# Two gated cross-attention layers with feed-forward blocks, in split single precision

A Trainium2 kernel in raw Bass, and a series of changes to it. Each change is traced through the code, then its result is given.

The kernel runs two attention layers, `attn0` and `attn1`, and their feed-forward parts; many matmul operands are split into a rounded high part and a low remainder and multiplied by `mm3`. `attn0` loops over the eight key-value heads, and for each one TensorE projects queries, keys and values, transposes the queries and keys through two PSUM banks `tbank`, and works through eight units of one query head and one batch entry. The list `order` numbers the transposed tiles of a turn; TensorE raises `pe_t`, ScalarE writes the high part and raises `t_hi`, VectorE writes the low part and raises `t_lo`, and the position in `order` fixes the count that each waits for. `ffn0` streams weight chunks through three staging slots, and at its end projects the second layer's queries, which the sync queue stores to `S.q_dram` and stacks into `S.qS` for `attn1`. Within each `nc.Block()` the engines are ordered by semaphore counts, with thresholds that grow by a fixed number per turn in the loops.

## The inputs

The reference program's inputs, by name, type and shape:

~~~text
x: float32 [2, 256, 512]
ctx_4096: float32 [2, 512, 512]
g_xattn: float32 [2]
g_ffn: float32 [2]
L0_xattn_Wq: float32 [512, 4096]
L0_xattn_Wk: float32 [512, 1024]
L0_xattn_Wv: float32 [512, 1024]
L0_xattn_Wo: float32 [4096, 512]
L0_xattn_q_norm_w: float32 [128]
L0_xattn_k_norm_w: float32 [128]
L0_ffn_gate_w: float32 [512, 8]
L0_ffn_up_w: float32 [512, 1024]
L0_ffn_down_w: float32 [1024, 512]
L0_ffn_fc1_w: float32 [512, 256]
L0_ffn_fc2_w: float32 [256, 512]
L0_ffn_expert_w: float32 [256, 256]
L0_ffn_ln_gamma: float32 [512]
L0_ffn_ln_beta: float32 [512]
L1_xattn_Wq: float32 [512, 512]
L1_xattn_Wk: float32 [512, 128]
L1_xattn_Wv: float32 [512, 128]
L1_xattn_Wo: float32 [512, 512]
L1_ffn_w_gate: float32 [256, 512]
L1_ffn_s_wgate: float32 [256]
L1_ffn_w_up: float32 [256, 512]
L1_ffn_s_wup: float32 [256]
L1_ffn_w_down: float32 [512, 256]
L1_ffn_s_wdown: float32 [512]
L1_ffn_inv_gate: float32 [512]
L1_ffn_inv_up: float32 [512]
L1_ffn_inv_inter: float32 [256]
~~~

## The kernel

This version passes the check below. Parts that the changes do not touch are left out, as marked.

~~~python
from contextlib import ExitStack
import concourse.bass as bass
from concourse import mybir
fp32 = mybir.dt.float32
f32r = mybir.dt.float32r
bf16 = mybir.dt.bfloat16
ALU = mybir.AluOpType
ACT = mybir.ActivationFunctionType
AX = mybir.AxisListType
P = 128
B, SQ, SC, HID = 2, 256, 512, 512
ROWS = B * SQ
RT = ROWS // P
KT = HID // P
HEADS, KVH, D0 = 32, 8, 128
GRP = HEADS // KVH
SKV = SC + SQ
KVT = SKV // P
NKT = B * KVT
LATENT_TILES = [b * KVT + SC // P + i for b in range(B) for i in range(SQ // P)]
CTX_TILES = [b * KVT + i for b in range(B) for i in range(SC // P)]
D1 = HID // HEADS
# ... lines 23 to 25 left out
RMS_EPS, LN_EPS, QMAX = 1e-6, 1e-5, 127.0
ROUND = 12582912.0
def f32(ap):
    return ap.bitcast(fp32)
class Shared:
    pass
def layernorm_stats(dve, x, stats, mv, done, base=0):
# ... lines 33 to 35 left out
    for t in range(RT):
        dve.bn_aggr(mv[:, t, :], stats[:, t, :]).then_inc(done, 1)
def rsqrt_rows(pool, out, var, add, half, step, base=0):
    pool.tensor_scalar(out, var, add, None, ALU.add).then_inc(step, 1)
    pool.wait_ge(step, base + 1)
    pool.tensor_tensor(out, out, half, ALU.pow).then_inc(step, 1)
def mm3(pe, out, a, b, start, stop):
# ... lines 43 to 45 left out
def attn0(nc, S, ctx, A):
# ... lines 47 to 57 left out
    const_done, stats_done, rstd_step = sem("const_done"), sem("stats_done"), sem("rstd_step")
    xn_done, tr_done, hi_done, lo_done, wq_hi = sem("xn_done"), sem("tr_done"), sem("hi_done"), sem("lo_done"), sem("wq_hi")
    ctx_hi, ctx_lo, tanh_done, wqk_step = sem("ctx_hi"), sem("ctx_lo"), sem("tanh_done"), sem("wqk_step")
    vH, vL = sb("vH", [P, NKT, D0], f32r), sb("vL", [P, NKT, D0], f32r)
    qTH, qTL = sb("qTH", [P, GRP, ROWS], f32r), sb("qTL", [P, GRP, ROWS], f32r)
    kTH, kTL = sb("kTH", [P, NKT * P], f32r), sb("kTL", [P, NKT * P], f32r)
    NP, NPT = 4, 4
    probs_mem = sb("probs", [P, NP * SKV], fp32)
    probs = probs_mem[:].rearrange("p (n k) -> p n k", n=NP)
    k_rows = probs_mem[:, 0:NKT * D0].rearrange("p (t d) -> p t d", d=D0)
    sq = probs_mem[:, NKT * D0:NKT * D0 + 3 * 512].rearrange("p (s h d) -> p s h d", s=3, d=D0)
    ptH, ptL = sb("ptH", [P, NPT, 512], f32r), sb("ptL", [P, NPT, 512], f32r)
    oTH, oTL = sb("oTH", [P, GRP, ROWS], f32r), sb("oTL", [P, GRP, ROWS], f32r)
    o_norm = sb("o_norm", [P, ROWS], fp32)
    ss, rn = sb("sumsq", [P, 40], fp32), sb("rnorm", [P, 40], fp32)
    negmax, rsum = sb("negmax", [P, 16], fp32), sb("rsum", [P, 16], fp32)
    ps = S.psum_in(ctx)
    score = [ps(f"score{i}", [P, 1024], fp32) for i in range(2)]
    tbank = [ps(f"tbank{i}", [P, 512], fp32) for i in range(2)]
    obank = [ps(f"obank{i}", [P, 512], fp32) for i in range(2)]
    pbank = [score[i // 2][:, (i % 2) * 512:(i % 2 + 1) * 512] for i in range(4)]
    U, CH = 2 * GRP, 3
    order = [("q", 0), ("k", 0), ("k", 1), ("k", 2)]
    for u in range(U):
        if u % 2 == 0 and u // 2 + 1 < GRP:
            order.append(("q", u // 2 + 1))
        if u % 2 == 1 and u >= 3:
            order.append(("r", (u - 3) // 2))
        order += [("p", CH * u + j) for j in range(CH)]
    order.append(("r", GRP - 1))
    at = {name: i for i, name in enumerate(order)}
    TC = len(order)
    NS, NKV = 2, NKT // 2
    wq_split, wkv_split, wo_split = S.wq_split, sem("wkv_split"), sem("wo_split")
    pe_q, act_q, pe_kv, act_kv, v_lo = sem("pe_q"), sem("act_q"), sem("pe_kv"), sem("act_kv"), sem("v_lo")
    NIT = RT + NKV
    ss_done, rn_done, normed = sem("ss_done"), sem("rn_done"), sem("normed")
    Q_NORMED, K_NORMED = RT, [RT + 2 * i + 2 for i in range(3)]
    pe_t, t_hi, t_lo = sem("pe_t"), sem("t_hi"), sem("t_lo")
    pe_s, s_max, s_exp, r_inv = sem("pe_s"), sem("s_max"), sem("s_exp"), sem("r_inv")
    pe_pv, o_hi, o_lo = sem("pe_pv"), sem("o_hi"), sem("o_lo")
    pe_wo, x_add = sem("pe_wo"), sem("x_add")
    LAST = KVH - 1
    def turns(eng, turn, last):
        with eng.Fori(0, LAST) as g:
            turn(g)
        last()
    with nc.Block() as block:
        @block.sync
        def _(sp):
            sp.dma_start(S.X[:], A.x.rearrange("b (t p) d -> p (b t) d", p=P)).then_inc(x_in, 16)
            S.load_wq(sp, 0)
            for b in range(B):
                sp.dma_start(ctx_stage[:, :, b * SC:(b + 1) * SC],
                             A.ctxT[b].rearrange("(t p) n -> p t n", p=P)).then_inc(ctx_in[b], 16)
            S.load_wkv(sp, 0)
            def turn(g):
                sp.wait_ge(wq_split, NS * g + NS)
                S.load_wo(sp, g)
                sp.wait_ge(wo_split, NS * g + NS)
                S.load_wq(sp, g + 1)
                sp.wait_ge(wkv_split, NS * g + NS)
                S.load_wkv(sp, g + 1)
            def last():
                sp.wait_ge(wq_split, NS * LAST + NS)
                S.load_wo(sp, LAST)
                sp.wait_ge(wkv_split, NS * LAST + NS)
                sp.dma_start(S.wkv_stage[:], A.wkv1.rearrange("(t p) n -> p t n", p=P)).then_inc(S.wkv1_in, 16)
            turns(sp, turn, last)
        @block.gpsimd
        def _(pool):
            def split(hi, lo, stage, arrived, g, done):
                pool.wait_ge(arrived, 16 * g + 16)
                zero = S.zero[:].unsqueeze(1).to_broadcast(list(stage.shape))
                pool.tensor_tensor(hi, stage, zero, ALU.add).then_inc(done, 1)
                pool.wait_ge(done, NS * g + 1)
                pool.tensor_tensor(lo, stage, f32(hi), ALU.subtract).then_inc(done, 1)
            def split_wq(g):
                split(wqH[:], wqL[:], S.wqo_stage[:], S.wq_in, g, wq_split)
            def split_wkv(g):
                split(wkvH[:], wkvL[:], S.wkv_stage[:], S.wkv_in, g, wkv_split)
            def split_wo(g):
                split(woH[:], woL[:], S.wqo_stage[:], S.wo_in, g, wo_split)
            def rsqrt_items(g):
                for it in range(NIT):
                    n = GRP if it < RT else 2
                    pool.wait_ge(ss_done, 2 * (NIT * g + it) + 2)
                    pool.tensor_tensor(rn[:, GRP * it:GRP * it + n], ss[:, GRP * it:GRP * it + n],
                                       S.neg_half[:, 0:n], ALU.pow).then_inc(rn_done, 1)
            def o_lo_part(g, h):
                pool.wait_ge(o_hi, GRP * g + h + 1)
                pool.tensor_tensor(oTL[:, h, :], o_norm[:], f32(oTH[:, h, :]), ALU.subtract).then_inc(o_lo, 1)
            pool.memset(S.ident[:], 0.0).then_inc(const_done, 1)
            pool.memset(S.neg_half[:], -0.5).then_inc(const_done, 1)
            pool.memset(S.zero[:], 0.0).then_inc(const_done, 1)
            pool.wait_ge(const_done, 3)
            pool.affine_select(out=S.ident[:], in_=S.ident[:], compare_op=ALU.not_equal, fill=1.0, base=0,
                               pattern=[[-1, P]], channel_multiplier=1).then_inc(const_done, 1)
            pool.wait_ge(stats_done, 2 * RT)
            rsqrt_rows(pool, rstd[:], mv[:, :, 1], LN_EPS, S.neg_half[:, 0:RT], rstd_step)
            for k in range(KT):
                pool.wait_ge(wq_hi, k + 1)
                i = pool.tensor_tensor(wqL[:, k, :], S.wqo_stage[:, k, :], f32(wqH[:, k, :]), ALU.subtract)
            i.then_inc(wq_split, 2)
            pool.wait_ge(wkv_split, 1)
            pool.tensor_tensor(wkvL[:], S.wkv_stage[:], f32(wkvH[:]), ALU.subtract).then_inc(wkv_split, 1)
            rsqrt_items(0)
            def turn(g):
                o_lo_part(g, 0)
                split_wo(g)
                o_lo_part(g, 1)
                pool.wait_ge(pe_q, RT * g + RT)
                split_wq(g + 1)
                pool.wait_ge(pe_kv, NKV * g + NKV)
                split_wkv(g + 1)
                for h in range(2, GRP):
                    o_lo_part(g, h)
                rsqrt_items(g + 1)
            def last():
                o_lo_part(LAST, 0)
                split_wo(LAST)
                o_lo_part(LAST, 1)
                pool.wait_ge(pe_kv, NKV * LAST + NKV)
                split(wkvH[:], wkvL[:], S.wkv_stage[:], S.wkv1_in, 0, S.wkv1_split)
                for h in range(2, GRP):
                    o_lo_part(LAST, h)
            turns(pool, turn, last)
        @block.scalar
        def _(act):
# ... lines 187 to 190 left out
            def split_inputs():
                act.wait_ge(S.wq_in, 16)
                for k in range(KT):
                    act.activation(wqH[:, k, :], S.wqo_stage[:, k, :], ACT.Copy).then_inc(wq_hi, 1)
                for t, tile in enumerate(LATENT_TILES):
                    act.wait_ge(tr_done, t + 1)
                    act.activation(S.kvH[:, :, tile * P:(tile + 1) * P],
                                   tbank[t % 2][:].rearrange("p (k n) -> p k n", k=KT), ACT.Copy).then_inc(hi_done, 1)
                for i, tile in enumerate(CTX_TILES):
                    act.wait_ge(ctx_in[i // (SC // P)], 16)
                    act.activation(S.kvH[:, :, tile * P:(tile + 1) * P], ctx_stage[:, :, i * P:(i + 1) * P],
                                   ACT.Copy).then_inc(ctx_hi, 1)
                act.wait_ge(S.wkv_in, 16)
                act.activation(wkvH[:], S.wkv_stage[:], ACT.Copy).then_inc(wkv_split, 1)
                act.wait_ge(small_in, 64)
                act.activation(S.tanh_g[:], gates[:], ACT.Tanh).then_inc(tanh_done, 1)
                act.wait_ge(wqk_step, 2)
            def evac_q(g, t):
                act.wait_ge(pe_q, RT * g + t + 1)
                act.activation(q_rows[:, t, :], pbank[t], ACT.Copy)
                if t == 3:
# ... lines 212 to 218 left out
                act.activation(k_rows[:, 2 * c:2 * c + 2, :], kv[:, :, 0:D0], ACT.Copy)
                act.wait_ge(ss_done, 2 * (NIT * g + RT + c - 3) + 2)
                act.activation(sq[:, (RT + c) % 3, 0:2], kv[:, :, 0:D0], ACT.Square).then_inc(act_kv, 1)
            def hi(g, name, out, scale=1.0):
                c = at[name]
                act.wait_ge(pe_t, TC * g + c + 1)
                act.activation(out, tbank[c % 2][:], ACT.Copy, scale=scale).then_inc(t_hi, 1)
            def hi_q(g, h):
                hi(g, ("q", h), qTH[:, h, :], scale=S.wqk[:])
            def hi_k(g, i):
                hi(g, ("k", i), kTH[:, 512 * i:512 * (i + 1)])
            def hi_p(g, c):
                if c >= NPT:
                    act.wait_ge(pe_pv, 24 * g + c - NPT + 1)
                hi(g, ("p", c), ptH[:, c % NPT, :])
            def factors(g, h):
                if h:
                    act.wait_ge(o_lo, GRP * g + h)
                hi(g, ("r", h), o_norm[:])
            def hi_o(g, h):
                act.wait_ge(t_lo, TC * g + at["r", h] + 1)
                act.activation(oTH[:, h, :], o_norm[:], ACT.Copy).then_inc(o_hi, 1)
            def exp(g, m):
                act.wait_ge(s_max, 16 * g + m + 1)
                if m >= NP:
                    act.wait_ge(pe_t, TC * g + at["p", CH * (m // 2 - 1) - 1] + 1)
                act.activation(probs[:, m % NP, :], score[m % 2][:, 0:SKV], ACT.Exp, bias=negmax[:, m:m + 1],
                               accum_out=rsum[:, m:m + 1]).then_inc(s_exp, 1)
# ... lines 247 to 290 left out
        def _(dve):
# ... lines 292 to 317 left out
            def sum_squares(g, it):
                n, a = item(it)[1], GRP * it
                dve.wait_ge(act_q if it < RT else act_kv,
                            RT * g + it + 1 if it < RT else NKV * g + it - RT + 1)
                dve.tensor_reduce(ss[:, a:a + n], sq[:, it % 3, 0:n], AX.X, ALU.add).then_inc(ss_done, 1)
                dve.wait_ge(ss_done, 2 * (NIT * g + it) + 1)
                dve.tensor_scalar(ss[:, a:a + n], ss[:, a:a + n], 1.0 / D0, RMS_EPS,
                                  ALU.mult, ALU.add).then_inc(ss_done, 1)
            def normalise(g, it):
                (rows, n), a = item(it), GRP * it
                dve.wait_ge(rn_done, NIT * g + it + 1)
                dve.tensor_tensor(rows, rows, rn[:, a:a + n].unsqueeze(2).to_broadcast([P, n, D0]),
                                  ALU.mult).then_inc(normed, 1)
            def v_lo_part(g, c):
                kv = pbank[c % 4].rearrange("p (t n) -> p t n", t=2)
                dve.tensor_tensor(vL[:, 2 * c:2 * c + 2, :], kv[:, :, D0:2 * D0],
                                  f32(vH[:, 2 * c:2 * c + 2, :]), ALU.subtract).then_inc(v_lo, 1)
            def fill_items(g, first):
                for it in range(first, NIT):
# ... lines 337 to 340 left out
                        normalise(g, it - 1)
                normalise(g, NIT - 1)
            def lo(g, name, out, hi, scale=None):
                c = at[name]
                dve.wait_ge(t_hi, TC * g + c + 1)
                if scale is None:
                    i = dve.tensor_tensor(out, tbank[c % 2][:], f32(hi), ALU.subtract)
                else:
                    i = dve.scalar_tensor_tensor(out, tbank[c % 2][:], scale, f32(hi), ALU.mult, ALU.subtract)
                i.then_inc(t_lo, 1)
            def lo_q(g, h):
                lo(g, ("q", h), qTL[:, h, :], qTH[:, h, :], scale=S.wqk[:])
            def lo_k(g, i):
                lo(g, ("k", i), kTL[:, 512 * i:512 * (i + 1)], kTH[:, 512 * i:512 * (i + 1)])
            def maximum(g, m):
# ... lines 356 to 362 left out
            def normalise_o(g, h):
                c = at["r", h]
                dve.wait_ge(t_hi, TC * g + c + 1)
                dve.wait_ge(pe_pv, 24 * g + 2 * CH * (h + 1))
                dve.tensor_tensor(o_norm[:], obank[h % 2][:], o_norm[:], ALU.mult).then_inc(t_lo, 1)
            def attend(g):
                for u in range(U):
# ... lines 370 to 414 left out
        def _(pe):
            def project_q(g, t):
# ... lines 417 to 419 left out
                for k in range(KT):
                    i = mm3(pe, pbank[t], (S.kvH[:, k, cols], S.kvL[:, k, cols]), (wqH[:, k, :], wqL[:, k, :]),
                            k == 0, k == KT - 1)
                i.then_inc(pe_q, 1)
            def project_kv(g):
                pe.wait_ge(wkv_split, NS * g + NS)
# ... lines 426 to 433 left out
                            i = mm3(pe, pbank[c % 4][:, 256 * j:256 * (j + 1)],
                                    (S.kvH[:, k, cols], S.kvL[:, k, cols]), (wkvH[:, k, :], wkvL[:, k, :]),
                                    k == 0, k == KT - 1)
                    i.then_inc(pe_kv, 1)
            def transposes(g, name, ins):
                c = at[name]
                if c >= 2:
                    pe.wait_ge(t_lo, TC * g + c - 1)
                for n, block_in in enumerate(ins):
                    i = pe.transpose(tbank[c % 2][:, n * P:(n + 1) * P], block_in, S.ident[:])
                i.then_inc(pe_t, 1)
            def transpose_k(g, i):
                pe.wait_ge(normed, NIT * g + K_NORMED[i])
                transposes(g, ("k", i), [k_rows[:, 4 * i + n, :] for n in range(4)])
            def transpose_q(g, h):
                if h == 0:
# ... lines 450 to 454 left out
            def scores(g, u):
                h, b = u // 2, u % 2
                if b == 0 and h:
                    pe.wait_ge(t_lo, TC * g + at["q", h] + 1)
                if h == 0:
                    pe.wait_ge(t_lo, TC * g + at["k", 1 + b] + 1)
                for m in (2 * u, 2 * u + 1):
                    if u:
# ... lines 463 to 469 left out
            def transpose_probs(g, u, j):
                if j == 0:
                    pe.wait_ge(s_exp, 16 * g + 2 * u + 2)
                transposes(g, ("p", CH * u + j),
                           [probs[:, (2 * u + qt) % NP, (2 * j + kt) * P:(2 * j + kt + 1) * P]
                            for kt in range(2) for qt in range(2)])
            def times_v(g, u, j):
                h, b, c = u // 2, u % 2, CH * u + j
                if u % 2 == 0 and j == 0 and h >= 2:
                    pe.wait_ge(t_lo, TC * g + at["r", h - 2] + 1)
                pe.wait_ge(t_lo, TC * g + at["p", c] + 1)
                for kt in range(2):
                    key = b * KVT + 2 * j + kt
                    part = slice(kt * 256, (kt + 1) * 256)
                    i = mm3(pe, obank[h % 2][:, b * SQ:(b + 1) * SQ], (vH[:, key, :], vL[:, key, :]),
                            (ptH[:, c % NPT, part], ptL[:, c % NPT, part]), j == 0 and kt == 0, j == CH - 1 and kt == 1)
                i.then_inc(pe_pv, 1)
            def attend(g):
                for u in range(U):
                    if u % 2 == 0 and u // 2 + 1 < GRP:
                        transpose_q(g, u // 2 + 1)
                    if u % 2 == 1 and u >= 3:
                        transpose_factors(g, (u - 3) // 2)
                    if u + 1 < U:
                        scores(g, u + 1)
                    for j in range(CH):
                        transpose_probs(g, u, j)
                        if u:
                            times_v(g, u - 1, j)
            def finish_units(g):
                for j in range(CH):
                    times_v(g, U - 1, j)
                transpose_factors(g, GRP - 1)
            def output(g, t):
                if t == 0:
                    pe.wait_ge(wo_split, NS * g + NS)
                    pe.wait_ge(o_lo, GRP * g + GRP)
                if t >= 2:
                    pe.wait_ge(x_add, RT * g + t - 1)
# ... lines 509 to 550 left out
def ffn0(nc, S, ctx, A):
    sb, sem, ps = S.sb_in(ctx), S.sem_in(ctx), S.psum_in(ctx)
    NI, NL = INT0 // P, LAT // P
    NQ = KT
# ... lines 555 to 588 left out
    CHUNK = 1024
# ... lines 590 to 600 left out
    ready = {name: i + 1 for name, i in number.items()}
    def staged(c):
        t, n = chunks[c][2].shape[1:]
        return slots[c % 3][:, 0:t * n].rearrange("p (t n) -> p t n", t=t)
# ... lines 605 to 614 left out
    tr1_bank = [bank[0], bank[1], bank[6], bank[7]]
    with nc.Block() as block:
        @block.sync
        def _(sp):
            def load(c):
                if c >= 3:
                    sp.wait_ge(w_split, c - 2)
                sp.dma_start(staged(c), chunks[c][1].rearrange("(t p) n -> p t n", p=P)).then_inc(slot_in[c % 3], 16)
            sp.dma_start(gate_stage[:], A.gate_w.rearrange("(t p) n -> p t n", p=P)).then_inc(w_in["gate"], 16)
            for c in range(3):
                load(c)
            sp.dma_start(gamma[:], A.ln_gamma.partition_broadcast(P)).then_inc(w_in["affine"], 16)
            sp.dma_start(beta[:], A.ln_beta.partition_broadcast(P)).then_inc(w_in["affine"], 16)
            for c in range(3, 5):
                load(c)
            for b in range(B):
                sp.wait_ge(k_lo, b + 1)
                for r in range(2):
                    sp.dma_start(S.k_dram[r, :, b * SC:(b + 1) * SC], f32(S.part[b][:, r, :])).then_inc(S.k_out, 16)
            sp.wait_ge(S.k_out, 64)
            sp.wait_ge(k_zeroed, 1)
            for s in range(2):
                S.load_k(sp, s, s)
            for c in range(5, len(chunks)):
                load(c)
            sp.wait_ge(w_split, len(chunks))
            sp.dma_start(S.wqo_stage[:], A.wq1.rearrange("(t p) n -> p t n", p=P)).then_inc(S.wq1_in, 16)
            for b in range(B):
                cols = slice(b * SQ, (b + 1) * SQ)
                for m in range(NQ):
                    sp.wait_ge(q_lo, NQ * b + m + 1)
                    for r in range(2):
                        sp.dma_start(S.q_dram[r, m * P:(m + 1) * P, cols], f32(qpart[:, m, r, :])).then_inc(S.q_out[m], 16)
                    if m == 1:
                        sp.wait_ge(S.q_out[0], 32 * (b + 1))
                        for s in range(2):
                            for n in range(4):
                                heads = S.q_dram[n // 2].rearrange("(h d) n -> d h n", d=D1)
                                sp.dma_start(f32(S.qS[D1 * n:D1 * (n + 1), s, :, cols]),
                                             heads[:, s * GRP:(s + 1) * GRP, cols]
                                             ).then_inc((S.stack_in, S.late_in)[b][s], 16)
        @block.gpsimd
        def _(pool):
            pool.memset(f32(S.kS[64:P, :, :]), 0.0).then_inc(k_zeroed, 1)
            pool.wait_ge(k_zeroed, 1)
            pool.wait_ge(stats_done, 2 * RT)
            rsqrt_rows(pool, rstd[:], mv[:, :, 1], LN_EPS, S.neg_half[:, 0:RT], rstd_step)
            pool.wait_ge(gate_split, 1)
            pool.tensor_tensor(gateL[:], gate_stage[:], f32(gateH[:]), ALU.subtract).then_inc(gate_split, 1)
            for c, (_, _, hi, lo) in enumerate(chunks):
                pool.wait_ge(w_hi, c + 1)
                pool.tensor_tensor(lo, staged(c), f32(hi), ALU.subtract).then_inc(w_split, 1)
            pool.wait_ge(pe_up, NI)
            pool.wait_ge(w_split, len(chunks))
            pool.memset(f32(S.qS[64:P, :, :, :]), 0.0).then_inc(S.q_zeroed, 1)
            pool.wait_ge(S.q_zeroed, 1)
            for t in range(RT):
                for var, out, done, step in ((mv2, rstd2, stats2_done, rstd2_step),
                                             (S.mv1, S.rstd1, stats3_done, S.rstd1_step)):
                    pool.wait_ge(done, 2 * t + 2)
                    rsqrt_rows(pool, out[:, t:t + 1], var[:, t, 1:2], LN_EPS, S.neg_half[:, 0:1], step, 2 * t)
        @block.vector
        def _(dve):
            layernorm_stats(dve, S.X, stats, mv, stats_done)
            dve.wait_ge(rstd_step, 2)
            for t in range(RT):
                dve.tensor_scalar(xn[:, t, :], S.X[:, t, :], mv[:, t, 0:1], rstd[:, t:t + 1],
                                  ALU.subtract, ALU.mult).then_inc(xn_done, 1)
            for b in range(B):
                dve.wait_ge(k_hi, b + 1)
                dve.tensor_tensor(S.part[b][:, 1, :], bank[4 + b][:], f32(S.part[b][:, 0, :]),
                                  ALU.subtract).then_inc(k_lo, 1)
            for t in range(RT):
                dve.wait_ge(xnT_done, t + 1)
                dve.tensor_tensor(xnTL[:, :, t * P:(t + 1) * P], bank[t][:].rearrange("p (k n) -> p k n", k=KT),
                                  f32(xnTH[:, :, t * P:(t + 1) * P]), ALU.subtract).then_inc(xnT_lo, 1)
            for i in range(NL):
                dve.wait_ge(lat_done, i + 1)
                dve.tensor_tensor(latTL[:, i, :], bank[i][:], f32(latTH[:, i, :]), ALU.subtract).then_inc(lat_lo, 1)
            for t in range(RT):
                dve.wait_ge(logits_done, 1)
                dve.max(top[:, t, :], logits[:, t, :]).then_inc(top_done, 1)
            dve.wait_ge(top_done, RT)
            dve.tensor_tensor(route[:], top[:, :, 0], top[:, :, 1], ALU.add).then_inc(route_done, 1)
# ... lines 699 to 713 left out
            def tile_stats(x, stats_t, mv_t, done, base):
                dve.bn_stats(stats_t, x).then_inc(done, 1)
                dve.wait_ge(done, base + 1)
                dve.bn_aggr(mv_t, stats_t).then_inc(done, 1)
            def normalise_1(t):
                dve.wait_ge(S.rstd1_step, 2 * t + 2)
                dve.tensor_scalar(xn1[:, t, :], S.X[:, t, :], S.mv1[:, t, 0:1], S.rstd1[:, t:t + 1],
                                  ALU.subtract, ALU.mult).then_inc(xn1_done, 1)
            for t in range(RT):
                dve.wait_ge(pe_fc2, t + 1)
                dve.wait_ge(y_copied, t + 1)
                dve.scalar_tensor_tensor(y[:, t, :], bank[4 + t][:], route[:, t:t + 1], y[:, t, :],
                                         ALU.mult, ALU.add).then_inc(y_done, 1)
                if t:
                    normalise_1(t - 1)
                dve.wait_ge(y_done, t + 1)
                tile_stats(y[:, t, :], stats2[:, t, :], mv2[:, t, :], stats2_done, 2 * t)
                dve.wait_ge(stats2_done, 2 * t + 2)
                dve.scalar_tensor_tensor(y[:, t, :], y[:, t, :], mv2[:, t, 0:1], gamma[:],
                                         ALU.subtract, ALU.mult).then_inc(affine_step, 1)
                dve.wait_ge(affine_step, 3 * t + 1)
                dve.wait_ge(rstd2_step, 2 * t + 2)
                dve.scalar_tensor_tensor(y[:, t, :], y[:, t, :], rstd2[:, t:t + 1], beta[:],
                                         ALU.mult, ALU.add).then_inc(affine_step, 1)
                dve.wait_ge(affine_step, 3 * t + 2)
                dve.scalar_tensor_tensor(S.X[:, t, :], y[:, t, :], S.tanh_g[:, 2:3], S.X[:, t, :],
                                         ALU.mult, ALU.add).then_inc(affine_step, 1)
                dve.wait_ge(affine_step, 3 * t + 3)
                tile_stats(S.X[:, t, :], stats[:, t, :], S.mv1[:, t, :], stats3_done, 2 * t)
            normalise_1(RT - 1)
            for b in range(B):
                for m in range(NQ):
                    dve.wait_ge(q_hi, NQ * b + m + 1)
                    dve.scalar_tensor_tensor(qpart[:, m, 1, :], qbank[b][m][:, 0:SQ], float(D1) ** -0.5,
                                             f32(qpart[:, m, 0, :]), ALU.mult, ALU.subtract).then_inc(q_lo, 1)
        @block.scalar
        def _(act):
            def hi_part(name):
                c = number[name]
                act.wait_ge(slot_in[c % 3], 16 * (c // 3 + 1))
                act.activation(chunks[c][2], staged(c), ACT.Copy).then_inc(w_hi, 1)
            def copy_k(b):
                act.wait_ge(pe_k, b + 1)
                act.activation(S.part[b][:, 0, :], bank[4 + b][:], ACT.Copy).then_inc(k_hi, 1)
            def copy_vT(b):
                act.wait_ge(pe_v, b + 1)
                act.activation(vT[:, b, :], bank[6 + b][:], ACT.Copy).then_inc(vT_done, 1)
            def copy_xnT(t):
                act.wait_ge(tr_done, t + 1)
                act.activation(xnTH[:, :, t * P:(t + 1) * P], bank[t][:].rearrange("p (k n) -> p k n", k=KT),
                               ACT.Copy).then_inc(xnT_done, 1)
            act.wait_ge(w_in["gate"], 16)
            act.activation(gateH[:], gate_stage[:], ACT.Copy).then_inc(gate_split, 1)
            copy_k(0)
            hi_part("fc1")
# ... lines 769 to 784 left out
            for i in range(NL):
                act.wait_ge(pe_lat, i + 1)
                act.activation(latTH[:, i, :], bank[i][:], ACT.Copy).then_inc(lat_done, 1)
            act.wait_ge(pe_logits, 1)
            act.activation(logits[:].rearrange("p t n -> p (t n)"), bank[3][:, 0:RT * NE], ACT.Copy).then_inc(logits_done, 1)
            def h_hi_part(i):
                act.wait_ge(h_done, i + 1)
                act.activation(hTH[:, i, :], relu[:, i % RT, :], ACT.Copy).then_inc(h_hi, 1)
            for i in range(NI):
                act.wait_ge(pe_up, i + 1)
                if i >= RT:
                    act.wait_ge(h_lo, i - RT + 1)
# ... lines 797 to 799 left out
                if i == 1:
                    for e in range(NL):
                        act.wait_ge(pe_exp, e + 1)
                        act.activation(expTH[:, e, :], bank[6 + e][:], ACT.Copy).then_inc(exp_done, 1)
                if i + 1 < NI:
                    hi_part(("up2", "up3", "down0", "down1", "down2", "down3", "fc2")[i])
            h_hi_part(NI - 1)
            for t in range(RT):
                act.wait_ge(pe_down, t + 1)
                if t == 0:
                    act.wait_ge(h_lo, NI)
                act.activation(y[:, t, :], bank[t][:], ACT.Copy).then_inc(y_copied, 1)
            for b in range(B):
                for t in (2 * b, 2 * b + 1):
                    act.wait_ge(tr1_done, t + 1)
                    act.activation(xnT1[:, :, t * P:(t + 1) * P], tr1_bank[t][:].rearrange("p (k n) -> p k n", k=KT),
                                   ACT.Copy).then_inc(xnT1_done, 1)
                for m in range(NQ):
                    act.wait_ge(pe_q, NQ * b + m + 1)
                    if b:
                        act.wait_ge(S.q_out[m], 32)
                    act.activation(qpart[:, m, 0, :], qbank[b][m][:, 0:SQ], ACT.Copy,
                                   scale=float(D1) ** -0.5).then_inc(q_hi, 1)
        @block.tensor
        def _(pe):
            pe.wait_ge(S.wkv1_split, 2)
            for b in range(B):
                cols = slice(b * SKV, b * SKV + SC)
                for k in range(KT):
# ... lines 829 to 887 left out
            pe.wait_ge(logits_done, 1)
            pe.wait_ge(exp_lo, NL)
            pe.wait_ge(relu_done, NI)
            for t in range(RT):
                rows = slice(t * P, (t + 1) * P)
                for k in range(NI):
                    if t == 0:
                        if k % 2 == 0:
                            pe.wait_ge(w_split, ready[f"down{k // 2}"])
                        pe.wait_ge(h_lo, k + 1)
                    i = mm3(pe, bank[t][:], (hTH[:, k, rows], hTL[:, k, rows]), (downH[:, k, :], downL[:, k, :]),
                            k == 0, k == NI - 1)
                i.then_inc(pe_down, 1)
                if t == 0:
                    pe.wait_ge(w_split, ready["fc2"])
                for k in range(NL):
                    i = mm3(pe, bank[4 + t][:], (expTH[:, k, rows], expTL[:, k, rows]), (fc2H[:, k, :], fc2L[:, k, :]),
                            k == 0, k == NL - 1)
                i.then_inc(pe_fc2, 1)
            free_q = [[(y_copied, 3), (y_done, 1), (y_done, 2), (y_copied, 4)], [(xnT1_done, 1), (xnT1_done, 2), (q_lo, 1), (q_lo, 2)]]
            for b in range(B):
                for t in (2 * b, 2 * b + 1):
                    pe.wait_ge(xn1_done, t + 1)
                    if b:
                        pe.wait_ge(y_done, t + 1)
                    for k in range(KT):
                        i = pe.transpose(tr1_bank[t][:, k * P:(k + 1) * P], xn1[:, t, k * P:(k + 1) * P], S.ident[:])
                    i.then_inc(tr1_done, 1)
                pe.wait_ge(S.wq1_in, 16)
                pe.wait_ge(xnT1_done, 2 * b + 2)
                for m in range(NQ):
                    pe.wait_ge(*free_q[b][m])
                    for k in range(KT):
                        i = pe.matmul(qbank[b][m][:, 0:SQ], S.wqo_stage[:, k, m * P:(m + 1) * P],
                                      xnT1[:, k, b * SQ:(b + 1) * SQ], start=k == 0, stop=k == KT - 1)
                    i.then_inc(pe_q, 1)
class Ffn1:
    def __init__(self, nc, S, ctx, A, free):
        sb, sem = S.sb_in(ctx), S.sem_in(ctx)
        self.S, self.A, self.free = S, A, free
        self.inv_gate, self.inv_up = sb("inv_gate", [P, HID], fp32), sb("inv_up", [P, HID], fp32)
        self.inv_inter, self.s_down = sb("inv_inter", [P, INT1], fp32), sb("s_down", [P, HID], fp32)
# ... lines 930 to 948 left out
    def w_pieces(self):
        S = self.S
        return ([(S.wqo_stage[:, k, :], self.s_gu, self.wguH[:, k, :], self.wguL[:, k, :]) for k in range(KT)]
                + [(self.wdn_stage[:, k, :], self.s_down, self.wdnH[:, k, :], self.wdnL[:, k, :]) for k in range(INT1 // P)])
    def loads(self, sp):
        A, S = self.A, self.S
# ... lines 955 to 1109 left out
def attn1(nc, S, ctx, A):
    sb, sem, ps = S.sb_in(ctx), S.sem_in(ctx), S.psum_in(ctx)
    SCT = SC // P
# ... lines 1113 to 1116 left out
    VW = 32
    vcol = sb("a_vcol", [P, 2, B * SCT, VW], fp32)
    NE_ = 2 * GRP
# ... lines 1120 to 1135 left out
    U = 2 * GRP
    NU = 2 * U
    QUADS = NU // GRP
    TURNS = KVH // 2
    STACK = 8 * 16
# ... lines 1141 to 1155 left out
        def _(sp):
            sp.dma_start(wo[:], A.wo1.rearrange("(t p) n -> p t n", p=P)).then_inc(wo_in, 16)
            def load_q(g, s):
                for n in range(4):
                    heads = S.q_dram[n // 2].rearrange("(h d) n -> d h n", d=D1)
                    sp.dma_start(f32(qS[D1 * n:D1 * (n + 1), s, :, :]),
                                 heads[:, bass.ds(g * GRP, GRP), :]).then_inc(stack_in[s], 16)
            for stored in S.q_out:
                sp.wait_ge(stored, 64)
            ffn.loads(sp)
            with sp.Fori(1, TURNS) as i:
                for s in range(2):
                    sp.wait_ge(pe_sT, NU * i - U + U * s)
                    S.load_k(sp, 2 * i + s, s)
                    load_q(2 * i + s, s)
            ffn.sync(sp)
        @block.gpsimd
        def _(pool):
            pool.memset(vcol[:], 0.0).then_inc(zeroed, 1)
            pool.wait_ge(zeroed, 1)
            pool.memset(vcol[:, :, :, D1:D1 + 1], 1.0).then_inc(ones_set, 1)
            ffn.fold(pool)
            ffn.gpsimd(pool)
        @block.scalar
        def _(act):
            def copy_o(r, c):
                act.wait_ge(pe_pv, r + 1)
                act.activation(o_quad[:, c, :], obank[c][:, 0:SQ], ACT.Copy).then_inc(o_copied, 1)
            def turn(i, first, last):
                for v in range(NU):
                    n, r = NU * i + v, QUADS * i + v // GRP
                    if v % GRP == 2 and (not first or v >= GRP):
                        copy_o(r - 1, (v // GRP - 1) % 2)
                    act.wait_ge(pe_sT, n + 1)
                    if v % GRP == 0 and (not first or v >= NE_):
                        act.wait_ge(pe_pv, r - 1)
                    act.activation(expo[:, v % NE_, :], scoreT[v % 2][:], ACT.Exp).then_inc(s_exp, 1)
            turns(act, turn)
            copy_o(QUADS * TURNS - 1, 1)
            for t in range(RT):
                act.wait_ge(pe_t, t + 1)
                act.activation(oT[:, :, t * P:(t + 1) * P], score[t % 2][:].rearrange("p (k n) -> p k n", k=KT),
                               ACT.Copy).then_inc(oT_done, 1)
            ffn.scalar(act)
        @block.vector
        def _(dve):
            dve.tensor_copy(ident_r[:], S.ident[:]).then_inc(ident_set, 1)
            def window(g, s):
                dve.tensor_copy(vcol[:, s, :, 0:D1], v_rows[:, :, bass.ds(g * D1, D1)]).then_inc(win, 1)
            def maxima(n, v):
                for t in range(2):
                    dve.wait_ge(pe_s, 2 * n + t + 1)
                    dve.tensor_reduce(negmax[:, 2 * (v % 2) + t:2 * (v % 2) + t + 1], score[t][:], AX.X, ALU.max,
                                      negate=True).then_inc(s_max, 1)
            def turn(i, first, last):
                for v in range(NU):
                    n, r = NU * i + v, QUADS * i + v // GRP
                    if not (last and v == NU - 1):
                        maxima(n + 1, (v + 1) % NU)
                    if v % GRP == 3 and (not first or v >= GRP):
                        finish_quad(i, r - 1, v // GRP - 1)
                    if v == 4 and not first:
                        dve.wait_ge(pe_pv, QUADS * i)
                        window(2 * i + 1, 1)
                    if v == 12 and not last:
                        dve.wait_ge(pe_pv, QUADS * i + 2)
                        window(2 * i + 2, 0)
            def finish_quad(i, r, w):
                b, g = w % 2, 2 * i + w // 2
                heads = obank[w % 2][:, SQ:2 * SQ].rearrange("p (t h d) -> p t h d", t=2, h=GRP)
                dve.wait_ge(pe_oT, r + 1)
                dve.reciprocal(o_inv[:, w % 2], heads[:, :, :, D1]).then_inc(o_step, 1)
                dve.wait_ge(o_step, 2 * r + 1)
                dve.tensor_tensor(
                    o_rows[:, 2 * b:2 * b + 2, bass.ds(g * GRP * D1, GRP * D1)].rearrange("p t (h d) -> p t h d", d=D1),
                    heads[:, :, :, 0:D1], o_inv[:, w % 2].unsqueeze(3).to_broadcast([P, 2, GRP, D1]), ALU.mult).then_inc(o_step, 1)
            dve.wait_ge(ones_set, 1)
            window(0, 0)
            window(1, 1)
            maxima(0, 0)
            turns(dve, turn)
            finish_quad(TURNS - 1, QUADS * TURNS - 1, QUADS - 1)
            def add_out(t):
                dve.wait_ge(pe_wo, t + 1)
                dve.scalar_tensor_tensor(S.X[:, t, :], halves[t], S.tanh_g[:, 1:2], S.X[:, t, :],
                                         ALU.mult, ALU.add).then_inc(x_add, 1)
            ffn.vector(dve, add_out, x_add)
        @block.tensor
        def _(pe):
            def scores(n, v, i):
                s, b, j = unit(v)
                if v % U == 0:
                    pe.wait_ge(stack_in[s], STACK * i + STACK)
                if isinstance(i, int) and i == 0 and b == 1 and j == 0:
                    pe.wait_ge(S.late_in[s], 64)
                for t in range(2):
                    if not (isinstance(n, int) and n == 0):
                        pe.wait_ge(s_max, 2 * n + t - 1)
                    q = b * SQ + t * P
                    pe.matmul(score[t][:], qS[:, s, j, q:q + P], kS[:, s, b * SC:(b + 1) * SC],
                              start=True, stop=True).then_inc(pe_s, 1)
# ... lines 1257 to 1272 left out
            def times_v(r, w, i, first):
                s, b = w // 2, w % 2
                if b == 0:
                    pe.wait_ge(win, 2 * i + s + 1)
                if not first or w >= 2:
                    pe.wait_ge(o_step, 2 * r - 2)
                pe.wait_ge(s_exp, GRP * r + GRP)
                for kt in range(SCT):
                    for j in range(GRP):
                        x = pe.matmul(obank[w % 2][VW * j:VW * (j + 1), 0:SQ], vcol[:, s, b * SCT + kt, :],
                                      expo[:, (GRP * w + j) % NE_, kt * SQ:(kt + 1) * SQ],
                                      start=kt == 0, stop=kt == SCT - 1)
                x.then_inc(pe_pv, 1)
# ... lines 1286 to 1321 left out
def flamingo(nc, A):
    outer = ExitStack()
    S = Shared()
    with outer:
        S.sb_in = lambda c: lambda name, shape, dt: c.enter_context(nc.sbuf_tensor(name, shape, dt))
        S.psum_in = lambda c: lambda name, shape, dt: c.enter_context(nc.psum_tensor(name, shape, dt))
        S.sem_in = lambda c: lambda name: outer.enter_context(nc.semaphore(name))
# ... lines 1329 to 1336 left out
        with ExitStack() as stages:
# ... lines 1338 to 1357 left out
            S.k_dram = nc.dram_tensor("k_scratch", (2, KV1, B * SC), fp32, kind="Internal").ap()
            S.k_out, S.rstd1_step, S.stack_in = sem("k_out"), sem("rstd1_step"), [sem(f"stack_in{i}") for i in range(2)]
            S.q_dram = nc.dram_tensor("q_scratch", (2, HEADS * D1, ROWS), fp32, kind="Internal").ap()
# ... lines 1361 to 1370 left out
_DIRECT = {'x': 'x', 'g_xattn': 'g_xattn', 'g_ffn': 'g_ffn', 'L0_xattn_Wq': 'wq0', 'L0_xattn_Wo': 'wo0',
# ... lines 1372 to 1377 left out
def kernel(**inputs):
# ... lines 1379 to 1392 left out
    for short, v in laid.items():
        v = _np.ascontiguousarray(v)
        arrays[f"in_{short}"] = v
        A.__dict__[short] = nc.dram_tensor(f"in_{short}", v.shape, _mybir.dt.from_np(v.dtype), kind="ExternalInput").ap()
    A.__dict__['out'] = nc.dram_tensor("out_x", (B, SQ, HID), _mybir.dt.float32, kind="ExternalOutput").ap()
# ... lines 1398 to 1401 left out
~~~

## The check

Each version is built for the chip and then run in the instruction-level simulator with its race detector on. The run must end, and the outputs must be finite and agree with the reference within bounds. A version can fail by a data race (a PSUM bank conflict among them), a semaphore race, a deadlock, NaN or inf, wrong values, a read of memory that it has not written, or a refusal by the build. The simulator fills memory that was never written with NaN and refuses most reads of bytes that still belong to an earlier tile.

## Change 1, to the kernel above

~~~diff
--- before.py
+++ after.py
@@ -61,7 +61,7 @@
     vH, vL = sb("vH", [P, NKT, D0], f32r), sb("vL", [P, NKT, D0], f32r)
     qTH, qTL = sb("qTH", [P, GRP, ROWS], f32r), sb("qTL", [P, GRP, ROWS], f32r)
     kTH, kTL = sb("kTH", [P, NKT * P], f32r), sb("kTL", [P, NKT * P], f32r)
-    NP, NPT = 4, 4
+    NP, NPT = 4, 5
     probs_mem = sb("probs", [P, NP * SKV], fp32)
     probs = probs_mem[:].rearrange("p (n k) -> p n k", n=NP)
     k_rows = probs_mem[:, 0:NKT * D0].rearrange("p (t d) -> p t d", d=D0)
@@ -72,7 +72,9 @@
     ss, rn = sb("sumsq", [P, 40], fp32), sb("rnorm", [P, 40], fp32)
     negmax, rsum = sb("negmax", [P, 16], fp32), sb("rsum", [P, 16], fp32)
     ps = S.psum_in(ctx)
-    score = [ps(f"score{i}", [P, 1024], fp32) for i in range(2)]
+    score_mem = ps("score", [P, 2048], fp32)
+    score = [score_mem[:, 1024 * i:1024 * (i + 1)] for i in range(2)]
+    spare = score_mem[:].rearrange("p (s n) -> p s n", s=2)[:, :, SKV:SKV + 256]
     tbank = [ps(f"tbank{i}", [P, 512], fp32) for i in range(2)]
     obank = [ps(f"obank{i}", [P, 512], fp32) for i in range(2)]
     pbank = [score[i // 2][:, (i % 2) * 512:(i % 2 + 1) * 512] for i in range(4)]
@@ -87,6 +89,12 @@
     order.append(("r", GRP - 1))
     at = {name: i for i, name in enumerate(order)}
     TC = len(order)
+    tplace = [n % CH if kind == "p" else c % 2 if c < 4 else 1 for c, (kind, n) in enumerate(order)]
+    tlast = [max((i for i in range(c) if tplace[i] == tplace[c]), default=None) for c in range(TC)]
+    def tile(c):
+        return spare if tplace[c] == 2 else tbank[tplace[c]][:].rearrange("p (s n) -> p s n", s=2)
+    def as_tile(ap):
+        return ap.rearrange("p (s n) -> p s n", s=2)
     NS, NKV = 2, NKT // 2
     wq_split, wkv_split, wo_split = S.wq_split, sem("wkv_split"), sem("wo_split")
     pe_q, act_q, pe_kv, act_kv, v_lo = sem("pe_q"), sem("act_q"), sem("pe_kv"), sem("act_kv"), sem("v_lo")
@@ -222,7 +230,7 @@
             def hi(g, name, out, scale=1.0):
                 c = at[name]
                 act.wait_ge(pe_t, TC * g + c + 1)
-                act.activation(out, tbank[c % 2][:], ACT.Copy, scale=scale).then_inc(t_hi, 1)
+                act.activation(as_tile(out), tile(c), ACT.Copy, scale=scale).then_inc(t_hi, 1)
             def hi_q(g, h):
                 hi(g, ("q", h), qTH[:, h, :], scale=S.wqk[:])
             def hi_k(g, i):
@@ -344,9 +352,9 @@
                 c = at[name]
                 dve.wait_ge(t_hi, TC * g + c + 1)
                 if scale is None:
-                    i = dve.tensor_tensor(out, tbank[c % 2][:], f32(hi), ALU.subtract)
+                    i = dve.tensor_tensor(as_tile(out), tile(c), as_tile(f32(hi)), ALU.subtract)
                 else:
-                    i = dve.scalar_tensor_tensor(out, tbank[c % 2][:], scale, f32(hi), ALU.mult, ALU.subtract)
+                    i = dve.scalar_tensor_tensor(as_tile(out), tile(c), scale, as_tile(f32(hi)), ALU.mult, ALU.subtract)
                 i.then_inc(t_lo, 1)
             def lo_q(g, h):
                 lo(g, ("q", h), qTL[:, h, :], qTH[:, h, :], scale=S.wqk[:])
@@ -437,10 +445,10 @@
                     i.then_inc(pe_kv, 1)
             def transposes(g, name, ins):
                 c = at[name]
-                if c >= 2:
-                    pe.wait_ge(t_lo, TC * g + c - 1)
+                if tlast[c] is not None:
+                    pe.wait_ge(t_lo, TC * g + tlast[c] + 1)
                 for n, block_in in enumerate(ins):
-                    i = pe.transpose(tbank[c % 2][:, n * P:(n + 1) * P], block_in, S.ident[:])
+                    i = pe.transpose(tile(c)[:, n // 2, n % 2 * P:(n % 2 + 1) * P], block_in, S.ident[:])
                 i.then_inc(pe_t, 1)
             def transpose_k(g, i):
                 pe.wait_ge(normed, NIT * g + K_NORMED[i])
@@ -494,7 +502,8 @@
                         scores(g, u + 1)
                     for j in range(CH):
                         transpose_probs(g, u, j)
-                        if u:
+                    if u:
+                        for j in range(CH):
                             times_v(g, u - 1, j)
             def finish_units(g):
                 for j in range(CH):
~~~

The change adds a third transpose place, `spare`, in the unused columns of the `score` memory, sets `NPT` to 5, and issues a unit's three probability transposes before `times_v`. Two things are to be checked: whether every write to `spare` is ordered against other engines' accesses to the same banks, including those through `pbank`, and whether `tlast` and `pe_pv` waits protect each place and `ptH` slot without a cycle.

`spare` takes columns 768 to 1023 of each half of `score_mem`. A bank holds 512 fp32 values, so its second half, columns 1792 to 2047, shares the tensor's fourth bank with columns 1536 to 1791 of `score[1][:, 0:SKV]`. At u = 0 TensorE issues `scores(g, 1)`, which fills `score[1]` for m = 3, and then the three tiles p0 to p2. Tile p2 is position 7, the first with place 2, so `tlast[7]` is None.

The waits ahead of its write are `s_exp` at 16g + 2, for m = 0 and 1, and `t_lo` at TC*g + 3 and TC*g + 5, for k1 and q1, whose transposes precede `scores(g, 1)`. VectorE's maximum over m = 3 reports through `s_max`, which none of these counts, and the splits of k1 and q1 need nothing from it. Nothing shown orders the PE write after that read in one bank. The Trainium skill's PSUM page makes this a collision even at disjoint columns.

The slots close without a circle: `hi_p` waits for `times_v` of tile c - 5, and p(3u+2) needs the split of p(3u-1), which needs `pe_pv` at 24g + 3u - 5, from unit u - 2. The bank conflict decides.

Verdict: it fails with a data race.

Result: the version failed with a data race.

~~~text
PsumBankConflict: PSUM bank conflict (core 0): PE WRITE(score) and the earlier DVE READ(score) both use PSUM bank 3, partitions 0-31, and nothing orders them: the earlier instruction is DVE instruction #71 and engine PE is only synchronized with DVE instructions through #70. Two engines may not access one 2048-byte PSUM bank within the same 32-partition quadrant at the same time, reads included and whether or not their bytes overlap (here partitions 0-127 on DVE and 0-127 on PE): the bank is one single-ported RAM per partition and the hardware does not arbitrate. On trn2 the NEFF runs to completion and NRT reports TRAINIUM_NC_ERROR_TYPE_PSUM_COLLISION (NRT_EXEC_COMPLETED_WITH_ERR, code 1004), a colliding read can return corrupted data and a colliding Activation or DVE write is mostly dropped; measured for every pairing of a PE write, an Activation read or write and a DVE read or write in one block, clean across quadrants and across banks. Order the two with a semaphore wait, or put them on different banks. (neuron-cc's scheduler fences such pairs, in a pass concourse does not run; Tile serializes the accesses to each PSUM bank.)
[cut]
~~~

## Change 2, to the kernel above

~~~diff
--- before.py
+++ after.py
@@ -95,7 +95,7 @@
     Q_NORMED, K_NORMED = RT, [RT + 2 * i + 2 for i in range(3)]
     pe_t, t_hi, t_lo = sem("pe_t"), sem("t_hi"), sem("t_lo")
     pe_s, s_max, s_exp, r_inv = sem("pe_s"), sem("s_max"), sem("s_exp"), sem("r_inv")
-    pe_pv, o_hi, o_lo = sem("pe_pv"), sem("o_hi"), sem("o_lo")
+    pe_pv, o_scaled, o_hi, o_lo = sem("pe_pv"), sem("o_scaled"), sem("o_hi"), sem("o_lo")
     pe_wo, x_add = sem("pe_wo"), sem("x_add")
     LAST = KVH - 1
     def turns(eng, turn, last):
@@ -168,10 +168,10 @@
                 o_lo_part(g, 1)
                 pool.wait_ge(pe_q, RT * g + RT)
                 split_wq(g + 1)
+                o_lo_part(g, 2)
                 pool.wait_ge(pe_kv, NKV * g + NKV)
                 split_wkv(g + 1)
-                for h in range(2, GRP):
-                    o_lo_part(g, h)
+                o_lo_part(g, 3)
                 rsqrt_items(g + 1)
             def last():
                 o_lo_part(LAST, 0)
~~~

The change allocates a semaphore `o_scaled` and, in GpSimd's `turn`, moves `o_lo_part(g, 2)` ahead of the `pe_kv` wait and `split_wkv(g + 1)`. Two things are to be checked: whether the third `o_hi` increment of a turn can arrive without anything that `split_wkv(g + 1)` produces, and whether `o_scaled`, as allocated here, leaves the build and the other semaphores unaffected.

The third `o_hi` increment of turn g is `hi_o(g, 2)`, behind the `t_lo` of r2. `normalise_o(g, 2)` raises that after r2's `t_hi` and `pe_pv` at 24g + 18. TensorE's `attend(g)` supplies both sources: `times_v(g, 5, 2)`, the eighteenth, at u = 6, and `transpose_factors(g, 2)` at u = 7. `factors(g, 2)` also needs `o_lo` at 4g + 2, raised by `o_lo_part(g, 1)`, still earlier in GpSimd's turn.

`split_wkv(g + 1)` raises `wkv_split` to 2g + 4, the count `project_kv(g + 1)` waits for. `attend(g)` never calls `project_kv`; it works on group g's `vH`, scores and `probs`. So the increment needs nothing from that split. `o_lo` still rises in the order h = 0 to 3, and `factors(g, 3)` still waits for 4g + 3 before overwriting `o_norm`.

The unpacking has four names and four `sem` calls, each entering its own `nc.semaphore`. `o_scaled` is a new name, so untouched lines cannot use it, and the diff neither raises it nor waits on it. All other counts stay as they were.

Verdict: it passes the check.

Result: the version passed the check.

## Change 3, to the kernel above

~~~diff
--- before.py
+++ after.py
@@ -81,12 +81,17 @@
     for u in range(U):
         if u % 2 == 0 and u // 2 + 1 < GRP:
             order.append(("q", u // 2 + 1))
-        if u % 2 == 1 and u >= 3:
-            order.append(("r", (u - 3) // 2))
+        if u % 2 == 0 and u:
+            order.append(("r", u // 2 - 1))
         order += [("p", CH * u + j) for j in range(CH)]
     order.append(("r", GRP - 1))
     at = {name: i for i, name in enumerate(order)}
     TC = len(order)
+    lows = {name: i for i, name in enumerate(name for name in order if name[0] != "r")}
+    TL = len(lows)
+    place = [n if kind == "p" and n < CH else {"p": n % CH, "q": 1, "k": c % 2, "r": 2}[kind] if c else 0
+             for c, (kind, n) in enumerate(order)]
+    user = [max((i for i in range(c) if place[i] == place[c]), default=None) for c in range(TC)]
     NS, NKV = 2, NKT // 2
     wq_split, wkv_split, wo_split = S.wq_split, sem("wkv_split"), sem("wo_split")
     pe_q, act_q, pe_kv, act_kv, v_lo = sem("pe_q"), sem("act_q"), sem("pe_kv"), sem("act_kv"), sem("v_lo")
~~~

The change moves the `"r"` entries of `order` to the even units and computes the tables `lows`, `place` and `user`. Two things are to be checked: whether the positions in `at` match the sequence in which each engine issues its transposes and splits, so that `pe_t`, `t_hi` and `t_lo` counts name the intended item, and whether `tbank[c % 2]` is free under the `t_lo` wait in `transposes`.

The new `order` puts q2 at position 11, r0 at 12 and p6, p7, p8 at 13 to 15. TensorE's `attend` still calls `transpose_factors` only at odd u from 3, so at u = 2 it issues q2 and then p6. Twelve tiles, positions 0 to 11, precede p6. Its wait for `t_lo` at 12 is met once q2 is split, and p6 raises `pe_t` to 13. `times_v(g, 1, 0)` follows and brings `pe_pv` to 4. All counts here are for g = 0.

Next p7, position 14, waits for `t_lo` at 13, with 12 reached. The split of p6 waits for `t_hi` at 14, and ScalarE's copy of p6 waits for `pe_t` at 14, which p7's transposes would raise. That is a circle. r0 cannot supply the missing count: `normalise_o(g, 0)` waits for `pe_pv` at 6, and those `times_v` calls stand behind p7.

Both `tbank` banks are free of unsplit tiles when p6 is written, since `t_lo` at 12 covers every earlier tile. `lows`, `place` and `user` are new names that the diff only computes. The mismatched positions stop the run.

Verdict: it deadlocks.

Result: the version deadlocked.

~~~text
DeadlockException: Deadlock detected!
simulate(): machine quiescent with 28 timeline(s) still parked — deadlock:
  core 0 I-1143: parked on SemWait { wait: SyncWait { sync_type: semaphore, id: 134, ant_name: Some("t_hi"), wait_mode: sem_ge_reg, wait_value: None, wait_reg: Some("DVE_tmp_1140") }, receive_overhead_ns: 7 }
  core 0 I-1145: parked on DeviceAcquire { device: Engine { engine: DVE, component: WAIT_STAGE }, role: OTHER, parts: DeviceParts { mask: 65535, mode: 0 } }
  core 0 I-151: parked on SemWait { wait: SyncWait { sync_type: semaphore, id: 141, ant_name: Some("o_hi"), wait_mode: sem_ge_reg, wait_value: None, wait_reg: Some("Pool_tmp_148") }, receive_overhead_ns: 35 }
  core 0 I-2023: parked on DeviceAcquire { device: Engine { engine: PE, component: WAIT_STAGE }, role: OTHER, parts: DeviceParts { mask: 65535, mode: 0 } }
[cut]
~~~

## Change 4, to the kernel above

~~~diff
--- before.py
+++ after.py
@@ -494,7 +494,8 @@
                         scores(g, u + 1)
                     for j in range(CH):
                         transpose_probs(g, u, j)
-                        if u:
+                    if u:
+                        for j in range(CH):
                             times_v(g, u - 1, j)
             def finish_units(g):
                 for j in range(CH):
~~~

The change makes TensorE's `attend` issue all three `transpose_probs` of a unit before the three `times_v` of the previous unit, instead of alternating them. Two things are to be checked: whether the `t_lo` wait of each transpose can be met by splits that need no `times_v` issued later, and whether the `pe_pv` wait in `hi_p` still keeps each of the four `ptH` and `ptL` slots until read.

A transpose at position c waits for `t_lo` at TC*g + c - 1, the split of position c - 2. For p(3u+2) that is p(3u), whose `hi_p` waits for `pe_pv` at 24g + 3u - 3, all of unit u - 2, issued during u - 1. For p(3u+1) it is p(3u-1), q, or, at odd u from 3, r((u-3)//2). The first needs only 3u - 4. The last needs `pe_pv` at 3u - 3 through `normalise_o`, again unit u - 2. No transpose of unit u needs a `times_v` of unit u - 1.

ScalarE may park at p(3u+1), which needs count 3u - 2, but p(3u+2) goes out without it. `times_v(g, u - 1, 0)` then runs on tiles already split and raises that count.

Tiles c and c - 4 share slot c % 4. `hi_p` waits for 24g + c - 3, which counts `times_v` of tile c - 4, and `lo` follows through `t_hi`, covering `ptL`. The `times_v` calls keep their order, and the skill's tensor engine page has matmuls complete in program order, so each count still names its tile.

Verdict: it passes the check.

Result: the version passed the check.
